# A change to a kernel

A Trainium2 kernel in raw Bass. Each change is traced through the code before it is run; then its result is given, and at the end why.

## The inputs

From the reference program:

~~~python
kernel_name = 'mk_sandwich_d2_jaxref_r8_0ca0b2'
~~~

The reference program's inputs, by name, type and shape:

~~~text
L0_attn_x: bfloat16 [1, 2048, 256]
L0_attn_Wq: bfloat16 [256, 256]
L0_attn_bq: bfloat16 [256]
L0_attn_Wk: bfloat16 [256, 64]
L0_attn_bk: bfloat16 [64]
L0_attn_Wv: bfloat16 [256, 64]
L0_attn_bv: bfloat16 [64]
L0_attn_Wo: bfloat16 [256, 256]
L0_ffn_W1: float32 [1024, 256]
L0_ffn_W2: float32 [256, 1024]
L0_ffn_W3: float32 [1024, 256]
L1_attn_weight: float32 [2, 256]
L1_attn_bias: float32 [256]
L1_attn_decay_value: float32 [2, 1]
L1_ffn_Wg: float32 [8, 256, 256]
L1_ffn_Wu: float32 [8, 256, 256]
L1_ffn_Wd: float32 [8, 256, 256]
L1_ffn_Wr: float32 [256, 8]
L1_ffn_temperature: float32 [1]
~~~

## The kernel

This version passes the check below. Parts that the changes do not touch are left out, as marked.

~~~python
from contextlib import ExitStack
import concourse.bass as bass
from concourse import mybir
P = 128
D = 256
KC = D // P
T = 2048
NT = T // P
TB = 4
B = TB * P
NB = T // B
DH = 16
G = 4
R = 4
HP = 32
NQKV = (G * R + 2 * G) * DH
H0 = 1024
C0 = H0 // P
E = 8
F1 = 256
# ... lines 21 to 29 left out
F32 = mybir.dt.float32
F32R = mybir.dt.float32r
# ... lines 32 to 37 stand in the diff
def max_tiles(s):
    qb = s // G
    return [(t, pr, c, B if c < qb else (t + 1) * P)
            for t in range(TB) for pr in range(2) for c in range(qb + 1)]
def exp_tiles(s):
# ... lines 43 to 87 stand in the diff
            at(2, ("prep13", (5, 6, 7, 9).index(s)))
        if s in (10, 12):
            at(2, ("hadamard", (s - 10) // 2))
# ... lines 91 to 160 stand in the diff
    plan1 = attention_plan()
    plan2 = ffn_plan()
# ... lines 163 to 169 stand in the diff
    lnb = index_of(plan1 + plan2, ("ln_stats",))
    lnf = index_of(plan2, ("ls",))
    xhi_no = index_of(plan2, ("x2T", "x3T"))
    back_no = index_of(plan2, ("x1T", "yT", "x2T", "mix", "x3T", "route", "wT", "yT2"))
    with ExitStack() as ctx:
        uid = [0]
        def sb(c, name, shape, dt):
            return c.enter_context(nc.sbuf_tensor(name, shape, dt))
        def sem(name):
            return ctx.enter_context(nc.semaphore(name))
        pair = [ctx.enter_context(nc.psum_tensor(f"pair{i}", [P, 2, B], F32)) for i in range(3)]
# ... lines 181 to 183 left out
        misc_bf = misc.bitcast(BF16).rearrange("p (c n) -> p c n", c=2)
        acc = pair[2]
        back_bf = tail[:, 0, :].bitcast(BF16).rearrange("p (c n) -> p c n", c=2)
        tail_tok = tail[:, :, :].rearrange("p h (t d) -> p (h t) d", d=D)
# ... lines 188 to 202 stand in the diff
        wr_raw = cst("wr_raw", [P, KC, E], F32)
        wr = [cst(f"wr{i}", [P, KC, E], F32R) for i in range(2)]
        x1 = cst("x1", [P, NT, D], BF16)
# ... lines 206 to 211 left out
        rsb = cst("rsb", [P, 3, TB], F32)
        vef = cst("vef", [P, 3, TB], F32)
# ... lines 214 to 221 stand in the diff
        w13 = [[sb(r1, f"w{m}_{i}", [P, KC, H0], F32R) for i in range(2)] for m in (1, 3)]
# ... lines 223 to 247 stand in the diff
        ybf = sb(r2, "ybf", [P, TB, D], BF16)
        pmax = [sb(r2, f"pmax{i}", [P, TB * R, NB], F32) for i in range(2)]
        negm = sb(r2, "negm", [P, TB, R], F32)
        rsum = sb(r2, "rsum", [P, TB, R], F32)
        S = {}
# ... lines 253 to 315 left out
            def link(ins):
                n[0] += 1
                ins.then_inc(s, 1)
                eng.wait_ge(s, n[0])
            return link
        def rope(eng, link, b):
            eng.wait_ge(S["misc_drained"], misc_no[("qkv", b, TB - 1)] + 1)
            if b == 0:
                eng.wait_ge(S["ld_w"], 64)
            link(eng.tensor_tensor(qkv[:], qkv[:], bqkv[:].unsqueeze(1).broadcast_to([P, TB, NQKV]), ALU.add))
            h = G * R + G
            for t in range(TB):
                tile = TB * b + t
                src = qkv[:, t, 0:h * DH].rearrange("p (h d) -> p h d", d=DH)
                o1 = rot1[:, t, :].rearrange("p (h d) -> p h d", d=DH)
                o2 = rot2[:, t, :].rearrange("p (h d) -> p h d", d=DH)
                hd = DH // 2
                eng.tensor_tensor(o1, src, cos[:, tile:tile + 1, :].broadcast_to([P, h, DH]), ALU.mult)
                eng.tensor_tensor(o2[:, :, 0:hd], src[:, :, hd:DH],
                                  sin[:, tile:tile + 1, 0:hd].broadcast_to([P, h, hd]), ALU.mult)
                last = eng.tensor_tensor(o2[:, :, hd:DH], src[:, :, 0:hd],
                                         sin[:, tile:tile + 1, hd:DH].broadcast_to([P, h, hd]), ALU.mult)
            link(last)
            if b >= 2:
                eng.wait_ge(S["misc_full"], misc_no[("qmT", G * (b - 1) - 1)] + 1)
                link(eng.memset(qtok[b % 2][:].rearrange("p t (h d) -> p (t h) d", d=HP)[:, :, DH:DH + 2], 0.0))
            if b:
                eng.wait_ge(S["misc_full"], misc_no[("kT", b - 1, 1)] + 1)
            nq = G * R
            for t in range(TB):
                o1 = rot1[:, t, :].rearrange("p (h d) -> p h d", d=DH)
                o2 = rot2[:, t, :].rearrange("p (h d) -> p h d", d=DH)
                eng.tensor_tensor(qtok[b % 2][:, t, :].rearrange("p (h d) -> p h d", d=HP)[:, :, 0:DH],
                                  o1[:, 0:nq, :], o2[:, 0:nq, :], ALU.add)
                kv = ktok[:, t, :].rearrange("p (g r d) -> p g r d", g=G, r=R)
                for r in range(R):
                    eng.tensor_tensor(kv[:, :, r, 0:DH], o1[:, nq:nq + G, :], o2[:, nq:nq + G, :], ALU.add)
            last = eng.tensor_copy(v[:, TB * b:TB * b + TB, :].rearrange("p t (g d) -> p t g d", d=HP)[:, :, :, 0:DH],
# ... lines 354 to 379 stand in the diff
                    zero_block(3)
# ... lines 381 to 440 left out
        def ln_stats_bf(dve, link, k, src):
            for t in range(TB):
                ins = nc.vector.bn_stats(bn6[:, k % 3, t, :], src[:, t, :])
            link(ins)
            for t in range(TB):
                ins = nc.vector.bn_aggr(mv[:, k % 3, t, :], bn6[:, k % 3, t, :])
            link(ins)
            link(nc.vector.tensor_copy(mvb[:, k % 3, :, :], mv[:, k % 3, :, :]))
            nc.vector.tensor_scalar(veb[:, k % 3, :], mvb[:, k % 3, :, 1], EPS, None, ALU.add
                                    ).then_inc(S["ve_ready"], 1)
        def ln_apply_bf(dve, link, k, src, dst):
            dve.wait_ge(S["sd_ready"], k + 1)
            link(nc.vector.reciprocal(rsb[:, k % 3, :], sdb[:, k % 3, :]))
            for t in range(TB):
                ins = nc.vector.tensor_scalar(dtmp[:, t, :], src[:, t, :], mvb[:, k % 3, t, 0:1], None, ALU.subtract)
            link(ins)
# ... lines 457 to 487 stand in the diff
                    dve.wait_ge(S["ring_full"], ring_no[it] + 1)
# ... lines 489 to 491 left out
                elif kind == "max_end":
                    s = it[1]
                    qb, g = divmod(s, G)
# ... lines 495 to 501 left out
                elif kind == "oT":
                    s = it[1]
                    qb, g = divmod(s, G)
# ... lines 505 to 512 left out
                    ).then_inc(S["misc_drained"], 1)
                elif kind == "w2T":
# ... lines 515 to 517 left out
                    nc.vector.scalar_tensor_tensor(
# ... lines 519 to 527 stand in the diff
                if kind == "xT":
                    if it[1]:
                        act.wait_ge(S["misc_full"], misc_no[("qkv", it[1] - 1, TB - 1)] + 1)
                    cp(xT[:], misc_bf).then_inc(S["misc_drained"], 1)
# ... lines 532 to 546 left out
                elif kind == "qmT":
                    s = it[1]
                    if s >= 2:
                        act.wait_ge(S["ring_full"], ring_no[last_exp[s - 2]] + 1)
                    cp(qmt[s % 2][:], misc_bf[:, 0, :]).then_inc(S["misc_drained"], 1)
                elif kind == "exp":
                    s, i = it[1:]
# ... lines 554 to 569 stand in the diff
                    cp(attT[:], misc_bf).then_inc(S["misc_drained"], 1)
                elif kind == "y":
                    b, h = it[1:]
                    if b and h == 0:
                        act.wait_ge(S["x1_ready"], b)
                    cp(ybf[:, 2 * h:2 * h + 2, :], misc.rearrange("p (t d) -> p t d", t=2)
                       ).then_inc(S["misc_drained"], 1)
                elif kind == "w2T":
                    h, q = it[1:]
# ... lines 579 to 588 stand in the diff
            def ring_turn(it):
                n = ring_no[it]
                if n >= 3:
                    prev = ring_seq[n - 3]
                    if prev[0] == "max":
                        pe.wait_ge(S["max_read"], max_no[prev] + 1)
# ... lines 595 to 609 stand in the diff
                                                    ident_b[:])
                    m.then_inc(S["misc_full"], 1)
                elif kind == "qkv":
                    b, t = it[1:]
                    pe.wait_ge(S["misc_drained"], misc_no[("xT", b)] + 1)
# ... lines 615 to 654 left out
                elif kind == "exp":
                    s, i = it[1:]
                    qb, g = divmod(s, G)
                    kt, pr, c0 = exp_tiles(s)[i]
# ... lines 659 to 662 left out
                    for j in range(2):
                        m = mm(ps[:, j, c0:B], kz[:, g, 2 * pr + j, P * kt:P * (kt + 1)], qmt[s % 2][:, c0:B],
                               start=True, stop=not diag)
                        if diag:
# ... lines 667 to 683 stand in the diff
                    pe.wait_ge(S["o_evac"], s + 1)
# ... lines 685 to 687 left out
                    m.then_inc(S["misc_full"], 1)
                elif kind == "aT":
# ... lines 690 to 694 left out
                    m.then_inc(S["misc_full"], 1)
                elif kind == "y":
                    b, h = it[1:]
                    pe.wait_ge(S["misc_drained"], misc_no[("aT", b)] + 1)
                    for t in range(2):
                        for c in range(KC):
# ... lines 701 to 706 stand in the diff
                    pe.wait_ge(S["ld_small"], 160)
                    m = mm(misc, had[:], st[1][:, B * q:B * (q + 1)], start=True, stop=True)
                    m.then_inc(S["misc_full"], 1)
        r2.close()
        r1.close()
        r3 = ctx.enter_context(ExitStack())
# ... lines 713 to 730 stand in the diff
                return True, n // C0, n % C0, n % C0 == C0 - 1
            m = n - NU0
            return False, m // UB, m % UB, m % UB == UB - 1
        def before(it, kinds):
            at = plan2.index(it)
# ... lines 736 to 738 left out
        n_misc, n_exp, n_max = len(misc_no), len(exp_no), len(max_no)
# ... lines 740 to 778 left out
        def split_targets(it):
            kind, j = it
            k = j if kind == "split_gu" else E + j
            half = st[k % 2][:].rearrange("p (m n) -> p m n", m=2)
# ... lines 783 to 791 left out
        def gpsimd_stage2(pool, link):
# ... lines 793 to 795 left out
            def low(n):
# ... lines 797 to 803 stand in the diff
                    root_bf(pool, lnb[it])
                elif kind == "ls":
                    k = lnf[it]
                    pool.wait_ge(S["stats_ready"], k + 1)
# ... lines 808 to 814 stand in the diff
                    first_ffn, b, u, _ = unit(n)
                    if not first_ffn:
                        e = u // FC
                        if u % (UB // 2) == 0:
                            pool.wait_ge(S[f"rows{e // 4}"], 16 * (b + 1))
# ... lines 820 to 826 stand in the diff
                    pool.wait_ge(S["split_hi"], k + 1)
# ... lines 828 to 830 left out
        def scalar_stage2(act, link):
            cp = lambda o, i: nc.scalar.activation(o, i, ACT.Copy)
            def high(n):
                if n < NU0:
                    act.wait_ge(S["mul_done"], n + 1)
                else:
                    act.wait_ge(S["scaled"], n - NU0 + 1)
# ... lines 838 to 849 stand in the diff
                    act.wait_ge(S["gu_full"], n + 1)
# ... lines 851 to 857 stand in the diff
                    if b >= 2:
                        act.wait_ge(S["gu_full"], C0 * (b - 1))
                    cp(X[b % 2][:], back_bf).then_inc(S["back_drained"], 1)
                elif kind == "x2T":
# ... lines 862 to 868 stand in the diff
                    last = C0 * (ab + 1) if ab < NB else NU0 + UB * (ab - NB + 1)
                    act.wait_ge(S["down_done"], last)
                    if ab:
                        prev = ("yT", ab - 1) if ab - 1 < NB else ("yT2", ab - 1 - NB)
                        act.wait_ge(S["back_full"], back_no[prev] + 1)
                    cp(yT[:], acc[:]).then_inc(S["acc_evac"], 1)
# ... lines 875 to 898 left out
        def vector_stage2(dve, link):
# ... lines 900 to 903 left out
            def source(it):
                what, b = it[1]
# ... lines 906 to 909 left out
                return xblk(x23, b)
# ... lines 911 to 926 stand in the diff
                                     ).then_inc(S["mul_done"], 1)
                elif kind == "ls":
                    what, b = it[1]
                    k = lnf[it]
                    if what in ("f", "z"):
                        dve.wait_ge(S["back_full"], back_no[("yT" if what == "f" else "yT2", b)] + 1)
# ... lines 933 to 938 left out
                    src = source(it)
# ... lines 940 to 987 left out
        def router_weights(dve, link, b):
# ... lines 989 to 1019 left out
            link(vv.reciprocal(rs[2][:], rs[0][:]))
# ... lines 1021 to 1031 stand in the diff
                if u == 0 and n:
                    pe.wait_ge(S["acc_evac"], b if first_ffn else NB + b)
                if not first_ffn and b == 0 and u % 4 == 0:
                    pe.wait_ge(S["split_done"], E + u // 4 + 1)
                hi, lo = hid[n % 3]
                for c in range(KC):
                    if first_ffn:
                        whi, wlo = (w[:, u, P * c:P * (c + 1)] for w in w2)
                    else:
                        e, f = divmod(u, FC)
                        whi, wlo = (w[:, e % 4, f, P * c:P * (c + 1)] for w in wd[e // 4])
                    mm(acc[:, c, :], whi, hi[:], start=(u == 0), stop=False)
                    mm(acc[:, c, :], whi, lo[:], start=False, stop=False)
                    m = mm(acc[:, c, :], wlo, hi[:], start=False, stop=last)
# ... lines 1046 to 1057 stand in the diff
                    if not first_ffn and b == 0 and u % FC == 0:
                        pe.wait_ge(S["split_done"], u // FC + 1)
                    for m_ in range(2):
                        ps = pair[n % 2][:, m_, :]
                        for c in range(KC):
# ... lines 1063 to 1067 left out
                            else:
# ... lines 1069 to 1071 left out
                                mm(ps, whi, xhi, start=(c == 0), stop=False)
# ... lines 1073 to 1083 stand in the diff
                        for t in range(TB):
                            m = nc.tensor.transpose(back_bf[:, c, P * t:P * (t + 1)], xn[:, t, P * c:P * (c + 1)],
                                                    ident_b[:])
                    m.then_inc(S["back_full"], 1)
                elif kind in ("yT", "yT2"):
                    pe.wait_ge(S["acc_evac"], it[1] + 1 + (NB if kind == "yT2" else 0))
# ... lines 1090 to 1128 left out
        def _(sp):
# ... lines 1130 to 1132 left out
        def _(pool):
            link = linker(pool, S["pool_step"])
            gpsimd_stage1(pool, link)
            gpsimd_stage2(pool, link)
# ... lines 1137 to 1152 stand in the diff
    bf = np.asarray(i["L0_attn_x"]).dtype
# ... lines 1154 to 1159 left out
    had = np.ones((1, 1), np.float32)
    while had.shape[0] < P:
        had = np.block([[had, had], [had, -had]])
# ... lines 1163 to 1174 left out
        "cos": tiled(np.concatenate([np.cos(ang), np.cos(ang)], axis=1)),
        "sin": tiled(np.concatenate([-np.sin(ang), np.sin(ang)], axis=1)),
# ... lines 1177 to 1197 left out
~~~

## The check

Each version is built for the chip and then run in the instruction-level simulator with its race detector on. The run must end, and the outputs must be finite and agree with the reference within bounds. A version can fail by a data race, a semaphore race, a deadlock, NaN or inf, wrong values, a read of memory that it has not written, or a refusal by the build. The simulator fills memory that was never written with NaN and refuses most reads of bytes that still belong to an earlier tile. The race detector takes semaphore waits and drains, with what follows from them, as order. Queue order serves between TensorE's matmuls and transposes, except in the row-tile case below; on another engine it does not order a compute instruction's write after an earlier compute instruction's read, whatever the distance. It also counts as data races, when nothing orders them, two engines on one PSUM bank and 32-partition quadrant, reads included; two matmuls from different row tiles of one tiling mode into one bank and quadrant; and two Pool instructions in which different Q7 cores both read or both write the same 16 partitions, the cores being counted from each operand's start partition. A wait on an engine's compute instruction covers its earlier compute instructions. Most reads of SBUF or PSUM bytes last written under another tensor's name are refused, padding included.

## Change 1, to the kernel above

~~~diff
--- before.py
+++ after.py
@@ -32,6 +32,8 @@
 BF16 = mybir.dt.bfloat16
 U32 = mybir.dt.uint32
 NS = NB * G
+PEXP = 6
+LEAD = 3
 NU0 = NB * C0
 UB = E * FC
 NU = NU0 + NB * UB
@@ -43,45 +45,60 @@
     qb = s // G
     return [(kt, pr, max(kt - TB * qb, 0) * P) for kt in range(TB * qb + TB) for pr in range(2)]
 def attention_plan():
-    plan = []
-    def prologue(b):
-        return ([("ln_stats", ("in", b)), ("ln_apply", ("in", b)), ("xT", b)] +
-                [("qkv", b, t) for t in range(TB)] + [("rope", b)])
-    plan += prologue(0) + [("kT", 0, 0), ("kT", 0, 1), ("qT", 0)]
-    for i in range(len(max_tiles(0))):
-        plan.append(("max", 0, i))
-        if i == 1:
-            plan.append(("qT", 1))
-    plan.append(("max_end", 0))
+    plan = [("ln_stats", ("in", 0)), ("ln_apply", ("in", 0)), ("xT", 0)]
+    plan += [("qkv", 0, t) for t in range(TB)] + [("rope", 0), ("kT", 0, 0), ("kT", 0, 1), ("qT", 0)]
+    maxima = [(s, i) for s in range(NS) for i in range(len(max_tiles(s)))]
+    begin = [maxima.index((s, 0)) for s in range(NS)] + [len(maxima)] * 2
+    issued = 0
+    def issue_maxima(upto):
+        nonlocal issued
+        upto = min(upto, len(maxima))
+        while issued < upto:
+            s, i = maxima[issued]
+            plan.append(("max", s, i))
+            issued += 1
+            if issued == begin[s + 1]:
+                plan.append(("max_end", s))
+                later.append(("qmT", s))
+    later = []
+    issue_maxima(2)
+    plan.append(("qT", 1))
+    issue_maxima(begin[1] + 2)
     waiting = []
     for s in range(NS):
         qb, g = divmod(s, G)
-        ms = [("max", s + 1, i) for i in range(len(max_tiles(s + 1)))] if s + 1 < NS else []
-        es = [("exp", s, i) for i in range(len(exp_tiles(s)))]
-        plan += ms[:2] + waiting
-        waiting = []
-        if s:
-            plan.append(("o_evac", s - 1))
-        plan.append(("qmT", s))
-        n = len(es)
+        n = len(exp_tiles(s))
         side = {}
         def at(i, *items):
-            side.setdefault(min(i, n - 1), []).extend(items)
+            assert i < n
+            for it in items:
+                side.setdefault(i, []).append(it)
         if s:
-            at(2, ("oT", s - 1))
-        if s and g == 0:
-            at(3, ("aT", qb - 1), ("y", qb - 1, 0), ("y", qb - 1, 1), ("ln_stats", ("post", qb - 1)))
-            at(6, ("ln_apply", ("post", qb - 1)), ("x1", qb - 1))
-        if g == 0 and qb + 1 < NB:
-            if qb == 0:
-                at(0, *prologue(1))
-            else:
-                at(8, *prologue(qb + 1)[:1])
-                at(11, *prologue(qb + 1)[1:])
-        if g == 1 and qb + 1 < NB:
-            at(n - 1, ("kT", qb + 1, 0), ("kT", qb + 1, 1))
+            at(3, ("oT", s - 1))
         if s + 2 < NS:
-            at(n // 2, ("qT", s + 2))
+            at(n // 2 - 2, ("qT", s + 2))
+        if g == 0 and s:
+            at(4, ("aT", qb - 1))
+            at(5, ("y", qb - 1, 0))
+            at(7, ("y", qb - 1, 1))
+            at(8, ("ln_stats", ("post", qb - 1)))
+            at(10, ("ln_apply", ("post", qb - 1)), ("x1", qb - 1))
+        if qb + 1 < NB:
+            nb = qb + 1
+            if g == 0:
+                base = 11 if s else 0
+                at(base - 2 if s else 0, ("ln_stats", ("in", nb)))
+                at(base if s else 2, ("ln_apply", ("in", nb)))
+                at(base + 1 if s else 4, ("xT", nb))
+                at(base + 2 if s else 5, ("qkv", nb, 0))
+                at(base + 3 if s else 6, ("qkv", nb, 1))
+                at(base + 4 if s else 7, ("qkv", nb, 2))
+            if g == 1:
+                at(0, ("qkv", nb, 3))
+                at(1 if s > 1 else 2, ("rope", nb))
+            if g == 2:
+                at(0 if s == 2 else 1, ("kT", nb, 0))
+                at(1 if s == 2 else 2, ("kT", nb, 1))
         if s == 3:
             at(1, ("decay",))
         if s in (5, 6, 7, 9):
@@ -91,70 +108,96 @@
         if s in (11, 13):
             at(5, ("w2T", (s - 11) // 2, 0))
             at(9, ("w2T", (s - 11) // 2, 1))
-        rest = ms[2:]
-        used = 0
-        for i, e in enumerate(es):
+        if s == 14:
+            at(6, ("ln_stats", ("ffn", 0)))
+            at(8, ("ln_apply", ("ffn", 0)))
+            at(11, ("x1T", 0))
+        for i in range(n):
             plan += side.get(i, [])
-            plan.append(e)
-            upto = (i + 1) * len(rest) // n
-            plan += rest[used:upto]
-            used = upto
-            waiting.append(("pv", s, i))
-            if len(waiting) > 2:
-                plan.append(waiting.pop(0))
-        if s + 1 < NS:
-            plan.append(("max_end", s + 1))
-    plan += waiting + [("o_evac", NS - 1), ("oT", NS - 1), ("aT", NB - 1), ("y", NB - 1, 0), ("y", NB - 1, 1),
-                       ("ln_stats", ("post", NB - 1)), ("ln_apply", ("post", NB - 1)), ("x1", NB - 1)]
+            if i == 0:
+                while later:
+                    plan.append(later.pop(0))
+            plan.append(("exp", s, i))
+            ready = list(later)
+            issue_maxima(begin[s + 1] + LEAD + (i + 1) * (begin[s + 2] - begin[s + 1]) // n)
+            for it in ready:
+                plan.append(it)
+                later.remove(it)
+            if i % 2:
+                waiting.append(("pv", s, i // 2))
+                if len(waiting) > 1:
+                    plan.append(waiting.pop(0))
+                    if waiting[0][1] != s or waiting[0][2] == 0:
+                        plan.append(("o_evac", s - 1))
+    return plan + waiting + [("o_evac", NS - 1)]
+LAST_BLOCK = [("oT", NS - 1), ("aT", NB - 1), ("y", NB - 1, 0), ("y", NB - 1, 1),
+              ("ln_stats", ("post", NB - 1)), ("ln_apply", ("post", NB - 1)), ("x1", NB - 1)]
+def ffn_plan():
+    TAKE = ("x1T", "yT", "x2T", "mix", "x3T", "route", "wT", "yT2", "lf")
+    plan = []
+    chains = []
+    holder = None
+    def after_ffn(b):
+        return [([("evac", b)], 1), ([("yT", b)], 1), ([("ls", ("f", b))], 2),
+                ([("lf", ("f", b)), ("add", ("f", b))], 1), ([("ls", ("m", b))], 2), ([("lf", ("m", b))], 1),
+                ([("x2T", b)], 2), ([("mix", b)], 1), ([("ls", ("d", b))], 2),
+                ([("lf", ("d", b)), ("add", ("d", b))], 1)]
+    def before_experts(b):
+        return [([("ls", ("e", b))], 2), ([("lf", ("e", b))], 1), ([("x3T", b)], 2), ([("route", b)], 2),
+                ([("route_exp", b)], 4), ([("wT", b)], 1)]
+    def after_experts(b):
+        return [([("evac2", b)], 1), ([("yT2", b)], 1), ([("ls", ("z", b))], 2),
+                ([("lf", ("z", b)), ("add", ("z", b)), ("store", b)], 1)]
+    def rows(b):
+        return [([("ln_stats", ("ffn", b))], 2), ([("ln_apply", ("ffn", b))], 2), ([("x1T", b)], 1)]
+    slot = 0
+    def run_slot():
+        nonlocal slot, holder
+        for ch in list(chains):
+            kind = ch[1][0][0][0][0]
+            if slot < ch[0] or kind in TAKE and holder not in (None, ch):
+                continue
+            items, wait = ch[1].pop(0)
+            plan.extend(items)
+            what = items[0][1][0] if kind == "lf" else ""
+            if kind in ("yT", "yT2", "mix") or what in ("m", "e"):
+                holder = ch
+            elif kind in ("x2T", "x3T") or what in ("f", "z", "d"):
+                holder = None
+            ch[0] = slot + wait
+            if not ch[1]:
+                chains.remove(ch)
+        slot += 1
+    chains.append([1, [([it], 1) for it in LAST_BLOCK] + [([("gate",)], 1)] + rows(1)])
+    for n in range(NU + 2):
+        if n == NU0 - C0:
+            chains.insert(0, [slot, before_experts(0)])
+        if n < NU:
+            plan.append(("gu", n))
+            if C0 <= n < NU0 and (n - C0) % 3 == 0:
+                plan.append(("split_gu", (n - C0) // 3))
+            if n >= NU0 and n % 2 == 0 and (n - NU0) // 2 < E // 2:
+                plan.append(("split_dn", (n - NU0) // 2))
+        run_slot()
+        if n >= 2:
+            plan.append(("down", n - 2))
+            k = n - 2
+            if k < NU0 and k % C0 == C0 - 1:
+                b = k // C0
+                chains.insert(0, [0, after_ffn(b)])
+                if b + 2 < NB:
+                    chains.append([0, rows(b + 2)])
+                if b == NB - 1:
+                    chains.append([slot + 22, before_experts(1)])
+            elif k >= NU0 and (k - NU0) % UB == UB - 1:
+                b = (k - NU0) // UB
+                chains.insert(0, [0, after_experts(b)])
+                if b + 2 < NB:
+                    chains.append([slot + 6, before_experts(b + 2)])
+        run_slot()
+    while chains:
+        run_slot()
     return plan
-def ffn_plan():
-    plan = [("ln_stats", ("ffn", 0)), ("ln_apply", ("ffn", 0)), ("x1T", 0)]
-    def after_ffn(b):
-        return [("yT", b), ("ls", ("f", b)), ("lf", ("f", b)), ("add", ("f", b)),
-                ("ls", ("m", b)), ("lf", ("m", b)), ("x2T", b), ("mix", b),
-                ("ls", ("d", b)), ("lf", ("d", b)), ("add", ("d", b))]
-    def before_experts(b):
-        return [("ls", ("e", b)), ("lf", ("e", b)), ("x3T", b), ("route", b), ("route_exp", b), ("wT", b)]
-    def after_experts(b):
-        return [("yT2", b), ("ls", ("z", b)), ("lf", ("z", b)), ("add", ("z", b)), ("store", b)]
-    side = []
-    n = 0
-    for b in range(NB):
-        if b == NB - 1:
-            side = before_experts(0) + side
-        for c in range(C0):
-            plan.append(("unit", n))
-            if b and c == 1:
-                plan.append(("evac", b - 1))
-            if c == 0 and b + 1 < NB:
-                plan.append(("ln_stats", ("ffn", b + 1)))
-            if c == 1 and b + 1 < NB:
-                plan += [("ln_apply", ("ffn", b + 1)), ("x1T", b + 1)]
-            if c >= (0 if b == NB - 1 else 1):
-                take = 3 if b == NB - 1 else 2
-                if b == NB - 1 and c == 0:
-                    take = 2
-                plan += side[:take]
-                side = side[take:]
-            if n % 3 == 2 and n // 3 < E:
-                plan.append(("split_gu", n // 3))
-            n += 1
-        side += after_ffn(b)
-    for b in range(NB):
-        if b + 1 < NB:
-            side += before_experts(b + 1)
-        for u in range(UB):
-            plan.append(("unit", n))
-            if u == 1:
-                plan.append(("evac", NB - 1) if b == 0 else ("evac2", b - 1))
-            if b == 0 and u % 2 == 0 and u // 2 < E // 2:
-                plan.append(("split_dn", u // 2))
-            if u >= 1:
-                plan += side[:2]
-                side = side[2:]
-            n += 1
-        side += after_experts(b)
-    return plan + [("flush",), ("evac2", NB - 1)] + side
 def index_of(plan, kinds):
     return {it: i for i, it in enumerate(x for x in plan if x[0] in kinds)}
 def sandwich_kernel(nc, a, out):
@@ -163,7 +206,7 @@
     ring_no = index_of(plan1, ("max", "exp"))
     max_no = index_of(plan1, ("max",))
     exp_no = index_of(plan1, ("exp",))
-    misc_no = index_of(plan1, ("xT", "qkv", "kT", "qT", "qmT", "oT", "aT", "y", "w2T"))
+    misc_no = index_of(plan1 + LAST_BLOCK, ("xT", "qkv", "kT", "qT", "qmT", "oT", "aT", "y", "w2T", "x1T"))
     ring_seq = [x for x in plan1 if x[0] in ("max", "exp")]
     last_max = [("max", s, len(max_tiles(s)) - 1) for s in range(NS)]
     last_exp = [("exp", s, len(exp_tiles(s)) - 1) for s in range(NS)]
@@ -188,15 +231,10 @@
         cst = lambda name, shape, dt: sb(ctx, name, shape, dt)
         ident_b = cst("ident_b", [P, P], BF16)
         ident_f = cst("ident_f", [P, P], F32)
-        had = cst("had", [P, P], F32)
-        upper = cst("upper", [P, KC, D], BF16)
-        neg_i = cst("neg_i", [P, KC], F32)
         rank = cst("rank", [P, E], F32)
         minus_half = cst("minus_half", [P, TB], F32)
         half = cst("half", [P, TB], F32)
         mix_bias = cst("mix_bias", [P, D], F32)
-        w0col = cst("w0col", [P, KC], F32)
-        w1row = cst("w1row", [P, D], F32)
         dvb = cst("dvb", [P, 2], F32)
         temp = cst("temp", [P, 1], F32)
         half_rt = cst("half_rt", [P, 1], F32)
@@ -214,8 +252,6 @@
         bn6f = cst("bn6f", [P, 3, TB, 6], F32)
         mvf = cst("mvf", [P, 3, TB, 2], F32)
         rsf = cst("rsf", [P, 3, TB], F32)
-        inv = cst("inv", [P, 2, KC], F32)
-        sq = cst("sq", [P, 16], F32)
         xn = cst("xn", [P, TB, D], BF16)
         dtmp = cst("dtmp", [P, TB, D], BF16)
         r1 = ctx.enter_context(ExitStack())
@@ -223,25 +259,32 @@
         w2 = [sb(r1, f"w2_{i}", [P, C0, D], F32R) for i in range(2)]
         wm = [sb(r1, f"wm_{i}", [P, KC, D], F32R) for i in range(2)]
         r2 = ctx.enter_context(ExitStack())
-        mask_q = sb(r2, "mask_q", [P, P], BF16)
-        mask_k = sb(r2, "mask_k", [P, P], BF16)
-        cos = sb(r2, "cos", [P, NT, DH], BF16)
-        sin = sb(r2, "sin", [P, NT, DH], BF16)
-        wqkv = sb(r2, "wqkv", [P, KC, NQKV], BF16)
-        wo = sb(r2, "wo", [P, KC, D], BF16)
-        bqkv = sb(r2, "bqkv", [P, NQKV], BF16)
-        kz = sb(r2, "kz", [P, G, R, T], BF16)
-        qtok = [sb(r2, f"qtok{i}", [P, TB, G * R * HP], BF16) for i in range(2)]
         ktok = sb(r2, "ktok", [P, TB, G * R * HP], BF16)
         kstack = sb(r2, "kstack", [P, G, B], BF16)
-        v = sb(r2, "v", [P, NT, G * HP], BF16)
-        pexp = [sb(r2, f"pexp{i}", [P, 2, B], BF16) for i in range(4)]
-        qt = [sb(r2, f"qt{i}", [P, B], BF16) for i in range(2)]
-        qmt = [sb(r2, f"qmt{i}", [P, B], BF16) for i in range(2)]
         qkv = sb(r2, "qkv", [P, TB, NQKV], BF16)
         rot1 = sb(r2, "rot1", [P, TB, 20 * DH], BF16)
         rot2 = sb(r2, "rot2", [P, TB, 20 * DH], BF16)
         xT = sb(r2, "xT", [P, KC, B], BF16)
+        cos = sb(r2, "cos", [P, NT, DH], BF16)
+        sin = sb(r2, "sin", [P, NT, DH], BF16)
+        wqkv = sb(r2, "wqkv", [P, KC, NQKV], BF16)
+        bqkv = sb(r2, "bqkv", [P, NQKV], BF16)
+        had = sb(r2, "had", [P, P], F32)
+        upper = sb(r2, "upper", [P, KC, D], BF16)
+        neg_i = sb(r2, "neg_i", [P, KC], F32)
+        w0col = sb(r2, "w0col", [P, KC], F32)
+        w1row = sb(r2, "w1row", [P, D], F32)
+        inv = sb(r2, "inv", [P, 2, KC], F32)
+        sq = sb(r2, "sq", [P, 16], F32)
+        mask_q = sb(r2, "mask_q", [P, P], BF16)
+        mask_k = sb(r2, "mask_k", [P, P], BF16)
+        wo = sb(r2, "wo", [P, KC, D], BF16)
+        kz = sb(r2, "kz", [P, G, R, T], BF16)
+        qtok = [sb(r2, f"qtok{i}", [P, TB, G * R * HP], BF16) for i in range(2)]
+        v = sb(r2, "v", [P, NT, G * HP], BF16)
+        pexp = [sb(r2, f"pexp{i}", [P, 2, B], BF16) for i in range(PEXP)]
+        qt = [sb(r2, f"qt{i}", [P, B], BF16) for i in range(2)]
+        qmt = [sb(r2, f"qmt{i}", [P, B], BF16) for i in range(2)]
         osb = [sb(r2, f"osb{i}", [P, B], F32) for i in range(2)]
         att = [sb(r2, f"att{i}", [P, TB, D], BF16) for i in range(2)]
         attT = sb(r2, "attT", [P, KC, B], BF16)
@@ -354,26 +397,25 @@
                                    qkv[:, :, h * DH:NQKV].rearrange("p t (g d) -> p t g d", d=DH))
             last.then_inc(S["roped"], 1)
         def gpsimd_stage1(pool, link):
-            link(nc.gpsimd.memset(kz[:, :, :, 0:B].bitcast(U32), 0))
-            link(nc.gpsimd.memset(qtok[0][:].bitcast(U32), 0))
-            link(nc.gpsimd.memset(ktok[:].bitcast(U32), 0))
-            link(nc.gpsimd.memset(ktok[:].rearrange("p t (h d) -> p (t h) d", d=HP)[:, :, DH:DH + 2], 1.0))
-            link(nc.gpsimd.memset(half[:], 0.5))
-            nc.gpsimd.memset(v[:], 1.0).then_inc(S["zeroed"], 1)
-            pool.wait_ge(S["zeroed"], 1)
-            link(nc.gpsimd.memset(minus_half[:], -0.5))
             def zero_block(b):
                 if b == 1:
                     link(nc.gpsimd.memset(qtok[1][:].bitcast(U32), 0))
                 nc.gpsimd.memset(kz[:, :, :, B * b:B * (b + 1)].bitcast(U32), 0).then_inc(S["zeroed"], 1)
                 pool.wait_ge(S["zeroed"], b + 1)
+            link(nc.gpsimd.memset(half[:], 0.5))
             for it in plan1:
                 if it[0] == "ln_stats":
                     root_bf(pool, lnb[it])
-                elif it[0] == "rope" and it[1]:
+                    if it == ("ln_stats", ("in", 0)):
+                        link(nc.gpsimd.memset(qtok[0][:].bitcast(U32), 0))
+                        link(nc.gpsimd.memset(ktok[:].bitcast(U32), 0))
+                        link(nc.gpsimd.memset(ktok[:].rearrange("p t (h d) -> p (t h) d", d=HP)[:, :, DH:DH + 2], 1.0))
+                        link(nc.gpsimd.memset(v[:], 1.0))
+                        zero_block(0)
+                        link(nc.gpsimd.memset(minus_half[:], -0.5))
+                        zero_block(1)
+                elif it[0] == "rope" and it[1] >= 2:
                     rope(pool, link, it[1])
-                elif it[0] == "rope":
-                    zero_block(1)
                 elif it == ("qT", 3):
                     zero_block(2)
                 elif it == ("qT", 5):
@@ -457,31 +499,37 @@
             for t in range(TB):
                 ins = nc.vector.tensor_scalar(dst[:, t, :], dtmp[:, t, :], rsb[:, k % 3, t:t + 1], None, ALU.mult)
             return ins
-        def vector_stage1(dve, link):
-            for it in plan1:
+        def layernorm_bf(dve, link, it):
+            what, b = it[1]
+            k = lnb[("ln_stats", it[1])]
+            src = ybf[:] if what == "post" else x1[:, TB * b:TB * b + TB, :]
+            if it[0] == "ln_stats":
+                if what == "in":
+                    dve.wait_ge(S[f"ld_x{b}"], 16)
+                elif what == "post":
+                    dve.wait_ge(S["misc_drained"], misc_no[("y", b, 1)] + 1)
+                ln_stats_bf(dve, link, k, src)
+            elif what == "post":
+                link(ln_apply_bf(dve, link, k, src, ybf))
+            else:
+                if what == "in" and b:
+                    dve.wait_ge(S["misc_full"], misc_no[("xT", b - 1)] + 1)
+                elif what == "ffn" and b < 2:
+                    dve.wait_ge(S["misc_full"], misc_no[("x1T", 0) if b else ("xT", NB - 1)] + 1)
+                elif what == "ffn":
+                    dve.wait_ge(S["back_full"], back_no[("x1T", b - 1)] + 1)
+                ln_apply_bf(dve, link, k, src, xn).then_inc(S["xn_ready"], 1)
+        def vector_stage1(dve, link, items):
+            for it in items:
                 kind = it[0]
                 if kind in ("ln_stats", "ln_apply"):
-                    (what, b) = it[1]
-                    k = lnb[("ln_stats", it[1])]
-                    src = x1[:, TB * b:TB * b + TB, :] if what == "in" else ybf[:]
-                    if kind == "ln_stats":
-                        if what == "in":
-                            dve.wait_ge(S[f"ld_x{b}"], 16)
-                        else:
-                            dve.wait_ge(S["misc_drained"], misc_no[("y", b, 1)] + 1)
-                        ln_stats_bf(dve, link, k, src)
-                    elif what == "in":
-                        if b:
-                            dve.wait_ge(S["misc_full"], misc_no[("xT", b - 1)] + 1)
-                        ln_apply_bf(dve, link, k, src, xn).then_inc(S["xn_ready"], 1)
-                    else:
-                        link(ln_apply_bf(dve, link, k, src, ybf))
+                    layernorm_bf(dve, link, it)
                 elif kind == "x1":
                     xb = x1[:, TB * it[1]:TB * it[1] + TB, :]
                     nc.vector.tensor_tensor(xb, xb, ybf[:], ALU.add).then_inc(S["x1_ready"], 1)
-                elif kind == "rope" and it[1] == 0:
-                    dve.wait_ge(S["zeroed"], 1)
-                    rope(dve, link, 0)
+                elif kind == "rope" and it[1] < 2:
+                    dve.wait_ge(S["zeroed"], 1 + it[1])
+                    rope(dve, link, it[1])
                 elif kind == "max":
                     s, i = it[1:]
                     t, pr, c, w = max_tiles(s)[i]
@@ -519,9 +567,9 @@
                         out=dst, in0=misc.rearrange("p (c d) -> p c d", c=TB), scalar=1.0 / 32,
                         in1=w2[0][:, TB * q:TB * q + TB, P * h:P * (h + 1)].bitcast(F32),
                         op0=ALU.mult, op1=ALU.subtract).then_inc(S["misc_drained"], 1)
-        def scalar_stage1(act, link):
+        def scalar_stage1(act, items):
             cp = lambda o, i: nc.scalar.activation(o, i, ACT.Copy)
-            for it in plan1:
+            for it in items:
                 kind = it[0]
                 if kind in misc_kinds_act:
                     act.wait_ge(S["misc_full"], misc_no[it] + 1)
@@ -554,16 +602,18 @@
                     kt, pr, c0 = exp_tiles(s)[i]
                     n = exp_no[it]
                     act.wait_ge(S["ring_full"], ring_no[it] + 1)
-                    if n >= 4:
-                        act.wait_ge(S["pv_done"], n - 3)
-                    nc.scalar.activation(pexp[n % 4][:, :, c0:B], pair[ring_no[it] % 3][:, :, c0:B], ACT.Exp,
+                    if n >= PEXP:
+                        act.wait_ge(S["pv_done"], (n - PEXP) // 2 + 1)
+                    nc.scalar.activation(pexp[n % PEXP][:, :, c0:B], pair[ring_no[it] % 3][:, :, c0:B], ACT.Exp,
                                          scale=DH ** -0.5).then_inc(S["exp_done"], 1)
                 elif kind == "o_evac":
                     s = it[1]
-                    act.wait_ge(S["pv_done"], exp_no[last_exp[s]] + 1)
+                    act.wait_ge(S["pv_done"], exp_no[last_exp[s]] // 2 + 1)
                     if s >= 2:
                         act.wait_ge(S["misc_full"], misc_no[("oT", s - 2)] + 1)
                     cp(osb[s % 2][:], o_ps).then_inc(S["o_evac"], 1)
+                elif kind == "x1T":
+                    cp(X[0][:], misc_bf).then_inc(S["misc_drained"], 1)
                 elif kind == "aT":
                     if it[1]:
                         act.wait_ge(S["misc_full"], misc_no[("y", it[1] - 1, 1)] + 1)
@@ -579,10 +629,9 @@
                     nc.scalar.activation(w2[0][:, TB * q:TB * q + TB, P * h:P * (h + 1)],
                                          misc.rearrange("p (c d) -> p c d", c=TB), ACT.Copy, scale=1.0 / 32
                                          ).then_inc(S["w2_ready"], 1)
-        misc_kinds_act = ("xT", "qkv", "kT", "qT", "qmT", "aT", "y", "w2T")
-        def tensor_stage1(pe):
+        misc_kinds_act = ("xT", "qkv", "kT", "qT", "qmT", "aT", "y", "w2T", "x1T")
+        def tensor_stage1(pe, items):
             mm = nc.tensor.matmul
-            first = True
             def misc_turn(it):
                 if misc_no[it]:
                     pe.wait_ge(S["misc_drained"], misc_no[it])
@@ -595,15 +644,14 @@
                     else:
                         pe.wait_ge(S["exp_done"], exp_no[prev] + 1)
                 return pair[n % 3]
-            for it in plan1:
+            for it in items:
                 kind = it[0]
-                if kind in ("xT", "qkv", "kT", "qT", "qmT", "oT", "aT", "y", "w2T"):
+                if it in misc_no:
                     misc_turn(it)
                 if kind == "xT":
                     pe.wait_ge(S["xn_ready"], it[1] + 1)
-                    if first:
+                    if it[1] == 0:
                         pe.wait_ge(S["ld_const"], 80)
-                        first = False
                     for c in range(KC):
                         for t in range(TB):
                             m = nc.tensor.transpose(misc_bf[:, c, P * t:P * (t + 1)], xn[:, t, P * c:P * (c + 1)],
@@ -667,17 +715,17 @@
                             m = mm(ps[:, j, c0:c0 + P], ident_b[:], mask_k[:], start=False, stop=True)
                     m.then_inc(S["ring_full"], 1)
                 elif kind == "pv":
-                    s, i = it[1:]
+                    s, kt = it[1:]
                     qb, g = divmod(s, G)
-                    kt, pr, c0 = exp_tiles(s)[i]
-                    n = exp_no[("exp", s, i)]
-                    pe.wait_ge(S["exp_done"], n + 1)
-                    if i == 0 and s:
+                    c0 = exp_tiles(s)[2 * kt][2]
+                    n = exp_no[("exp", s, 2 * kt)]
+                    pe.wait_ge(S["exp_done"], n + 2)
+                    if kt == 0 and s:
                         pe.wait_ge(S["o_evac"], s)
-                    for j in range(2):
-                        r = 2 * pr + j
+                    for r in range(R):
                         m = mm(o_ps[HP * r:HP * (r + 1), c0:B], v[:, kt, HP * g:HP * (g + 1)],
-                               pexp[n % 4][:, j, c0:B], start=(kt == 0), stop=(kt == TB * qb + TB - 1))
+                               pexp[(n + r // 2) % PEXP][:, r % 2, c0:B], start=(kt == 0),
+                               stop=(kt == TB * qb + TB - 1))
                     m.then_inc(S["pv_done"], 1)
                 elif kind == "oT":
                     s = it[1]
@@ -701,6 +749,13 @@
                             m = mm(misc[:, D * t:D * (t + 1)], attT[:, c, P * (2 * h + t):P * (2 * h + t + 1)],
                                    wo[:, c, :], start=(c == 0), stop=(c == KC - 1))
                     m.then_inc(S["misc_full"], 1)
+                elif kind == "x1T":
+                    pe.wait_ge(S["xn_ready"], NB + 1)
+                    for c in range(KC):
+                        for t in range(TB):
+                            m = nc.tensor.transpose(misc_bf[:, c, P * t:P * (t + 1)], xn[:, t, P * c:P * (c + 1)],
+                                                    ident_b[:])
+                    m.then_inc(S["misc_full"], 1)
                 elif kind == "w2T":
                     h, q = it[1:]
                     pe.wait_ge(S["butter_done"], h + 1)
@@ -713,18 +768,20 @@
         wb = [sb(r3, f"wb{h}", [P, E // 2, B], F32) for h in range(2)]
         wd = [[sb(r3, f"wd{h}_{i}", [P, E // 2, FC, D], F32R) for i in range(2)] for h in range(2)]
         sb(r3, "kept_wm", [P, 2 * KC * D], F32)
-        wgu = [[sb(r3, f"w{m}_{i}", [P, E, KC, F1], F32R) for i in range(2)] for m in ("gate", "up")]
-        X = [sb(r3, f"X{i}", [P, KC, B], F32R) for i in range(5)]
+        X0 = sb(r3, "X0", [P, KC, B], F32R)
         act_s = [sb(r3, f"act{i}", [P, B], F32) for i in range(3)]
         hid = [[sb(r3, f"hid{j}_{i}", [P, B], F32R) for i in range(2)] for j in range(3)]
+        X = [X0] + [sb(r3, f"X{i}", [P, KC, B], F32R) for i in range(1, 6)]
+        wgu = [[sb(r3, f"w{m}_{i}", [P, E, KC, F1], F32R) for i in range(2)] for m in ("gate", "up")]
         tok = sb(r3, "tok", [P, TB, D], F32)
         yT = sb(r3, "yT", [P, KC, B], F32)
         x23 = sb(r3, "x23", [P, NT, D], F32)
         wT = sb(r3, "wT", [E, B], F32)
-        rt = [sb(r3, f"rt{i}", [P, TB, E], F32) for i in range(8)]
-        rs = [sb(r3, f"rs{i}", [P, TB], F32) for i in range(4)]
+        router = dtmp[:].rearrange("p t d -> p (t d)").bitcast(F32)
+        rt = [router[:, TB * E * i:TB * E * (i + 1)].rearrange("p (t e) -> p t e", t=TB) for i in range(8)]
+        rs = [router[:, TB * E * 8 + TB * i:TB * E * 8 + TB * (i + 1)] for i in range(4)]
         scratch = nc.dram_tensor("router_rows", [NB, E, B], F32).ap()
-        x3_parts = lambda b: (X[0], X[4]) if b % 2 == 0 else (X[1], X[3])
+        x3_parts = lambda b: (X[4], X[5]) if b % 2 == 0 else (X[0], X[1])
         xblk = lambda x, b: x[:, TB * b:TB * b + TB, :]
         def unit(n):
             if n < NU0:
@@ -797,7 +854,6 @@
                 pool.wait_ge(S["hi_done"], n + 1)
                 g.tensor_tensor(hid[n % 3][1][:], act_s[n % 3][:], hid[n % 3][0][:].bitcast(F32), ALU.subtract
                                 ).then_inc(S["lo_done"], 1)
-            pool.wait_ge(S["x1_ready"], NB)
             for it in plan2:
                 kind = it[0]
                 if kind == "ln_stats":
@@ -808,7 +864,9 @@
                     link(g.tensor_scalar(vef[:, k % 3, :], mvf[:, k % 3, :, 1], EPS, None, ALU.add))
                     g.tensor_tensor(rsf[:, k % 3, :], vef[:, k % 3, :], minus_half[:], ALU.pow
                                     ).then_inc(S["rstd_ready"], 1)
-                elif kind == "unit":
+                elif kind == "gate":
+                    pool.wait_ge(S["x1_ready"], NB)
+                elif kind == "gu":
                     n = it[1]
                     if n:
                         low(n - 1)
@@ -820,7 +878,7 @@
                         pool.wait_ge(S["mul_done"], n + 1)
                         g.tensor_tensor(act_s[n % 3][:], act_s[n % 3][:], wb[e // 4][:, e % 4, :], ALU.mult
                                         ).then_inc(S["scaled"], 1)
-                elif kind == "flush":
+                elif it == ("down", NU - 2):
                     low(NU - 1)
                 elif kind in ("split_gu", "split_dn"):
                     k, parts = split_targets(it)
@@ -838,12 +896,16 @@
                 if n >= 3:
                     act.wait_ge(S["down_done"], n - 2)
                 cp(hid[n % 3][0][:], act_s[n % 3][:]).then_inc(S["hi_done"], 1)
-            act.wait_ge(S["x1_ready"], NB)
             for it in plan2:
                 kind = it[0]
+                if it in LAST_BLOCK:
+                    scalar_stage1(act, [it])
+                    continue
                 if kind in ("x1T", "x2T", "x3T", "route", "wT"):
                     act.wait_ge(S["back_full"], back_no[it] + 1)
-                if kind == "unit":
+                if kind == "gate":
+                    act.wait_ge(S["x1_ready"], NB)
+                elif kind == "gu":
                     n = it[1]
                     if n:
                         high(n - 1)
@@ -851,7 +913,7 @@
                     if n >= 3:
                         act.wait_ge(S["lo_done"], n - 2)
                     nc.scalar.activation(act_s[n % 3][:], pair[n % 2][:, 0, :], ACT.Silu).then_inc(S["silu_done"], 1)
-                elif kind == "flush":
+                elif it == ("down", NU - 2):
                     high(NU - 1)
                 elif kind == "x1T":
                     b = it[1]
@@ -862,7 +924,8 @@
                     cp(X[2][:], tail[:]).then_inc(S["x_hi"], 1)
                 elif kind == "x3T":
                     b = it[1]
-                    act.wait_ge(S["gu_full"], C0 * (NB - 1) if b == 0 else NU0 + UB * (b - 1))
+                    if b:
+                        act.wait_ge(S["gu_full"], NU0 + UB * (b - 1))
                     cp(x3_parts(b)[0][:], tail[:]).then_inc(S["x_hi"], 1)
                 elif kind in ("evac", "evac2"):
                     ab = acc_block(it)
@@ -911,16 +974,12 @@
             for it in plan2:
                 kind = it[0]
                 if kind in ("ln_stats", "ln_apply"):
-                    b = it[1][1]
-                    k = lnb[("ln_stats", it[1])]
-                    src = xblk(x1, b)
-                    if kind == "ln_stats":
-                        ln_stats_bf(dve, link, k, src)
-                    else:
-                        if b:
-                            dve.wait_ge(S["back_full"], back_no[("x1T", b - 1)] + 1)
-                        ln_apply_bf(dve, link, k, src, xn).then_inc(S["xn_ready"], 1)
-                elif kind == "unit":
+                    layernorm_bf(dve, link, it)
+                elif it in LAST_BLOCK:
+                    vector_stage1(dve, link, [it])
+                elif kind == "gate":
+                    dve.wait_ge(S["x1_ready"], NB)
+                elif kind == "gu":
                     n = it[1]
                     dve.wait_ge(S["silu_done"], n + 1)
                     vv.tensor_tensor(act_s[n % 3][:], act_s[n % 3][:], pair[n % 2][:, 1, :], ALU.mult
@@ -1021,11 +1080,8 @@
             vv.tensor_tensor(gold[:], gold[:], wide(rs[2]), ALU.mult).then_inc(S["weights_ready"], 1)
         def tensor_stage2(pe):
             mm = nc.tensor.matmul
-            pe.wait_ge(S["x1_ready"], NB)
             pe.wait_ge(S["max_read"], n_max)
             pe.wait_ge(S["exp_done"], n_exp)
-            pe.wait_ge(S["o_evac"], NS)
-            pe.wait_ge(S["misc_drained"], n_misc)
             def down(n):
                 first_ffn, b, u, last = unit(n)
                 pe.wait_ge(S["lo_done"], n + 1)
@@ -1046,12 +1102,19 @@
                 m.then_inc(S["down_done"], 1)
             for it in plan2:
                 kind = it[0]
-                if kind in ("x1T", "yT", "x2T", "mix", "x3T", "route", "wT", "yT2") and back_no[it]:
+                if it in LAST_BLOCK:
+                    tensor_stage1(pe, [it])
+                elif kind == "gate":
+                    pe.wait_ge(S["x1_ready"], NB)
+                    pe.wait_ge(S["misc_drained"], n_misc)
+                elif kind in ("x1T", "yT", "x2T", "mix", "x3T", "route", "wT", "yT2") and back_no[it]:
                     pe.wait_ge(S["back_drained"], back_no[it])
-                if kind == "unit":
+                if kind == "gu":
                     n = it[1]
                     first_ffn, b, u, last = unit(n)
-                    if u == 0:
+                    if n == 0:
+                        pe.wait_ge(S["misc_drained"], misc_no[("x1T", 0)] + 1)
+                    elif u == 0:
                         pe.wait_ge(S["back_drained"], back_no[("x1T" if first_ffn else "x3T", b)] + 1)
                     if n >= 2:
                         pe.wait_ge(S["mul_done"], n - 1)
@@ -1073,11 +1136,8 @@
                                 mm(ps, whi, xlo, start=False, stop=False)
                                 m = mm(ps, wlo, xhi, start=False, stop=(c == KC - 1))
                     m.then_inc(S["gu_full"], 1)
-                    if n >= 2:
-                        down(n - 2)
-                elif kind == "flush":
-                    down(NU - 2)
-                    down(NU - 1)
+                elif kind == "down":
+                    down(it[1])
                 elif kind == "x1T":
                     pe.wait_ge(S["xn_ready"], NB + it[1] + 1)
                     for c in range(KC):
@@ -1137,16 +1197,16 @@
         @block.scalar
         def _(act):
             link = linker(act, S["act_step"])
-            scalar_stage1(act, link)
+            scalar_stage1(act, plan1)
             scalar_stage2(act, link)
         @block.vector
         def _(dve):
             link = linker(dve, S["dve_step"])
-            vector_stage1(dve, link)
+            vector_stage1(dve, link, plan1)
             vector_stage2(dve, link)
         @block.tensor
         def _(pe):
-            tensor_stage1(pe)
+            tensor_stage1(pe, plan1)
             tensor_stage2(pe)
 def host_layout(i):
     import numpy as np
~~~

### Trace

1. Hunks, in order.
 - Constants: `PEXP = 6`, `LEAD = 3`.
 - `attention_plan`: running `issue_maxima`, `pv` per key tile, `ffn` block 0 moved into s = 14, block 3's tail moved to `LAST_BLOCK`.
 - `ffn_plan`: slot-driven `chains` with a `holder` for the tail PSUM.
 - `misc_no`: counts `x1T` and `LAST_BLOCK`.
 - SBUF: constants moved into r2, r2 reordered, r3 starts its reusable part with `X0`, six X buffers, `rt`/`rs` inside `dtmp`, new `x3_parts`.
 - Pool stage 1: memsets moved behind the first root; rope 1 goes to the vector engine.
 - Vector, scalar and tensor stages: item lists, `gate`, `gu`, `down`, and new `pv_done` counts.

2. `pexp` ring. Exp n writes slot n % 6 after `pv_done >= (n - PEXP) // 2 + 1`. For n = 6 that is 1, the pv of exps 0 and 1. For n = 7 it is also 1, and for n = 8 it is 2. The pv waits `exp_done >= n + 2` with n even, covering both halves. `o_evac` for s = 0 waits 7 // 2 + 1 = 4, and there are four pv items. Each count matches its producer.

3. Does `o_evac` land between the last pv of s-1 and the first of s? At s = 1, i = 1, `waiting` is [(0,3), (1,0)]. The pop emits (0,3), `waiting[0][2] == 0` holds, and `o_evac 0` follows. At i = 3 the head is (1,1), so none is added. The return line adds the last. `oT` sits at position 3, after it.

4. Maxima. At s = 2, n = 8, the first max of s = 4 comes at i = 5, since 3 + 6 exceeds 8. `kT` of block 1 is at 0 and 1, `qT 4` at 2, and rope 1 at s = 1. The producers precede. The largest `at` index in block 1 is 15, below 16.

5. Overlays. r1 is 32768 + 16384 + 4096 = 53248 bytes; r3's `wb`, `wd` and `kept_wm` are 16384 + 32768 + 4096, the same. `X0` (4096) then lies exactly on `ktok` (4*512*2 = 4096). `ktok` is last read by kT of block 3 in s = 10; `x1T` writes X0 in s = 14 after a later `misc_full`, so that read is ordered. `act_s` (4096 to 10240) covers `kstack` and part of `qkv`. `hid` (to 22528) covers the rest of `qkv`, `rot1`, `rot2`, `xT`, `cos`, `sin`, `wqkv`, `bqkv`, `had` and 256 bytes of `upper`; the visible readers finish before unit 0. X1 to X5 lie over `wo` and `kz`, and X1 is written only after the gate. The printed order holds.

6. Space: r3 grows by one X buffer (4096) less 1088 of router tiles, and the permanent constants shrink by 2656, so growth is some 350 bytes. Some constants are left out, so the total cannot be formed. `router` offers 512 fp32 of `dtmp` and uses 272. The last `ln_apply` on `dtmp` (rows 3, near slot 40) precedes the first route.

7. Gate. `LAST_BLOCK` begins at slot 1, the gate is at slot 8 (n = 4), and `x1T 1` at slot 13 (n = 6), before gu 8 needs it. The first `split_gu`, at n = 8, is behind the gate on Pool, whose `x1_ready >= 4` follows every kz read.

8. Expert chains: is each block's weight row produced in time? At iteration n, the first `run_slot` has slot 2n and the second 2n + 1. Pool's gu for an expert unit runs `pool.wait_ge(S[f"rows{e // 4}"], 16 * (b + 1))` at u = 0, before incrementing `scaled`. The scalar engine's gu n + 1 runs `high(n)`, which waits `scaled >= n - NU0 + 1`. So `("wT", b)` has to sit before the scalar engine's gu following the block's first unit.

9. Block 0, from slot 48. `ls` 48, `lf` 50, `x3T` 51. `after_ffn(2)` enters at 51 and takes the holder with `yT` at 52; its `lf f` at 55 frees it. Route runs at 55 and `route_exp` at 57; `wT` may run from 61. `lf m` holds at 58, `x2T` frees at 59, `mix` holds at 61 and `lf d` frees at 64, so `wT 0` is at slot 64. That is behind gu 32 but before gu 33. Scalar's gu 32 uses `mul_done` for unit 31, so it reaches `wT` without `scaled`. Close, but it works.

10. Block 1. `chains.append([slot + 22, before_experts(1)])` runs at k = 31, n = 33, where slot is 67, so the chain starts at 89. `ls` 89, then 2; `lf` 91, then 1; `x3T` 92, then 2; `route` 94, then 2; `route_exp` 96, then 4; `wT` not before 100. The holder is free through this, as `after_ffn(3)` ends at slot 80. Block 1's first unit is NU0 + 16 = 48, whose gu precedes slot 96; gu 49 precedes slot 98. `x3T` at 92 is in time, but `wT 1` comes only after gu 50. At 100 it also loses to `yT2` of block 0 (inserted at slot 99) and moves to 103.

11. Following the wait. Pool at gu 48 waits `rows0 >= 32`. The SP lines are left out, but `16 * (b + 1)` is one DMA completion per block, and block 1's rows cannot exist before its `wT`. The scalar engine issues silu 48, then at gu 49 enters `high(48)` and waits `scaled >= 17`, which only Pool's gu 48 supplies. The scalar copy of `wT 1` is queued behind that wait. Hence Pool waits for rows, rows for `wT 1`, and `wT 1` for the scalar engine, which waits for Pool.

12. Could another engine break the cycle? PE stops at gu 50 on `mul_done >= 49 + 1 - 1`'s successor; corrected in step 13. Neither it nor the vector engine increments `scaled`.

13. PE's count is `n - 1` = 49 for gu 50, met by unit 48's product. It issues gu 50, then stops at gu 51, which needs 50, since silu 49 lies behind the blocked `high(48)`. PE's own `wT` is later still.

14. Later blocks: block 2 starts at 99 + 6 = 105 and could reach `wT` at 116, before gu 64. Only block 1 misses its slot. The cycle is in the queue orders, so it should stop every run, with no earlier race found in the printed lines. The forecast is a hang in the expert phase.

Verdict before the run: it deadlocks (chance of passing: 7 in 100).

### Result

The version deadlocked.

~~~text
DeadlockException: Deadlock detected!
simulate(): machine quiescent with 32 timeline(s) still parked — deadlock:
  core 0 I-156: parked on SemWait { wait: SyncWait { sync_type: semaphore, id: 148, ant_name: Some("x4_ready"), wait_mode: sem_ge_imm, wait_value: Some(1), wait_reg: None }, receive_overhead_ns: 0 }
  core 0 I-2479: parked on SemWait { wait: SyncWait { sync_type: semaphore, id: 137, ant_name: Some("scaled"), wait_mode: sem_ge_imm, wait_value: Some(17), wait_reg: None }, receive_overhead_ns: 4 }
  core 0 I-4507: parked on SemWait { wait: SyncWait { sync_type: semaphore, id: 135, ant_name: Some("silu_done"), wait_mode: sem_ge_imm, wait_value: Some(50), wait_reg: None }, receive_overhead_ns: 7 }
  core 0 I-686: parked on SemWait { wait: SyncWait { sync_type: semaphore, id: 155, ant_name: Some("rows0"), wait_mode: sem_ge_imm, wait_value: Some(32), wait_reg: None }, receive_overhead_ns: 8 }
[cut]
~~~

## Trying a fix

Steps 10 and 11 found it: Pool is parked on `rows0` 32, the scalar engine on `scaled` 17, and the vector engine on `silu_done` 50 follows. The offset `slot + 22` sets it off; a repair must place `wT 1` before gu 49, as blocks 2 and 3 already do.

~~~diff
--- before.py
+++ after.py
@@ -189,5 +189,5 @@
                     chains.append([0, rows(b + 2)])
                 if b == NB - 1:
-                    chains.append([slot + 22, before_experts(1)])
+                    chains.append([slot + 16, before_experts(1)])
             elif k >= NU0 and (k - NU0) % UB == UB - 1:
                 b = (k - NU0) // UB
~~~

The chain starts at 67 + 16 = 83; `x3T 1` falls at 86, `route` at 88, `route_exp` at 90 and `wT 1` at 94, before gu 48. `after_ffn(3)` frees the holder at 80, and `yT2` of block 0 comes at 100. `X0` and `X1` are still guarded by `gu_full` 32, and no space changes. The left-out row loads, and anything in later expert blocks that the hang hid, remain the risk. Chance of passing: 82 in 100.

The patched version passed the check.

The run confirms the cure: starting the chain at 83 puts `wT 1` ahead of the gu instructions that need its rows, and no further fault shows in the simulator; the patched version was not run on a chip. No overlap set out in the change is given up. That `gu_full` 32 guards `X1` rests on left-out vector lines; only the wait for the scalar write of `X0` is printed.

## Why change 1 failed

The deciding rule comes from the code: a wait never ends when its supplier needs, directly or through other engines, an instruction queued behind that wait on the same engine. Before the change, `side += before_experts(b + 1)` stood ahead of block b's units, and two side items per unit brought `wT 1` after unit 41, well before block 1. A chip would hang too; the Trainium skill's page on debugging hangs gives unsatisfiable semaphore waits as a cause.

The trace in hindsight. The forecast was right, by the real cause. Steps 8, 10 and 11 decided it, and their counts hold.

Step 12 is false where it has PE stop at gu 50, as step 13 says. Step 13 is false where it has PE issue gu 50 and "then" stop at gu 51. After gu 50 comes slot 100 with `("yT2", 0)`, which waits for `acc_evac >= 0 + 1 + 4` = 5. That increment needs scalar's `evac2` of block 0, at slot 99, behind the blocked gu 49. PE stops there at the latest; `down` 48 would also block, on `lo_done >= 49`. The printed part of the message does not show PE's wait.

Step 11's link from `rows0` to `wT` rested on left-out SP lines. The patched version, which moves only this chain, bears it out, and its pass shows no second fault behind the deadlock.

To carry over. When a software-pipelined plan starts a side chain at a fixed slot offset, count the slot of its last item, holder delays included, and compare it, on each engine that the chain still needs, with the first instruction that waits for its product, directly or through another engine. An engine with no part left in the chain may wait earlier, as Pool does at gu 32 for block 0.
